# A change to a kernel

A Trainium2 kernel in Tile for eight cores. Each change is traced through the code before it is run; then its result is given, and at the end why.

## The inputs

From the reference program:

~~~python
kernel_name = 'mk_audio_tower_d1_tok_aud1d512_r4_cd9c0c'
~~~

The reference program's inputs, by name, type and shape, before any split over the cores:

~~~text
x: bfloat16 [4, 20000]
L0_tok_W: bfloat16 [48, 128]
L0_tok_b: bfloat16 [128]
L0_tok_effective_scale: bfloat16 [1]
L0_attn_q_real: bfloat16 [128]
L0_attn_q_imag: bfloat16 [128]
L0_attn_k_real: bfloat16 [128]
L0_attn_k_imag: bfloat16 [128]
L0_attn_v_real: bfloat16 [128]
L0_attn_v_imag: bfloat16 [128]
L0_ffn_W_router: bfloat16 [128, 8]
L0_ffn_W1: bfloat16 [8, 128, 512]
L0_ffn_b1: bfloat16 [8, 512]
L0_ffn_W2: bfloat16 [8, 512, 128]
L0_ffn_b2: bfloat16 [8, 128]
~~~

## The kernel

This version passes the check below.

~~~python
import re
import numpy as np
import ml_dtypes
import concourse.bass as bass
from concourse import mybir
F32 = mybir.dt.float32
BF16 = mybir.dt.bfloat16
ALU = mybir.AluOpType
ACT = mybir.ActivationFunctionType
AX = mybir.AxisListType
P = 104
HALF = 416
NK = 832
D = 128
E = 8
EPS = 1e-5
ORDER = """
S00 Z tl mx00 qc hc0 S01 V1 V0 mx01 vc2 S11 hc1 mc0 S30 vc0 mx11 NT0 S10 nc0a mx30 vc1 T00 hc3 mx10 ex00 T01
S20 ex01 mc1 S21 mx20 NT1 hc2 PV0 mx21 nc1a T10 rec0 mc2 T11 ac0 ex10 bs0 ex11 S31 x2_0v ag0 NT2 mx31 ln0 PV1
sd0 nc2v rs0 mc3 rec1 XP0 T21 ac1 xc0a T20 ex21 bs1 lg0 ex20 x2_1v ag1 ra0 F00 ln1 F01 rb0 rc0 PV2 rl00a rd0
rl01a NT3 G00 re0 rec2 F02 rf0 rs1 sd1 ac2 F03 cb0 nc3a G01 rl02a rg0 x2_2 bs2 XP1 ctp0 rl03a st00 T30 ag2 F04
xc1v ctc0 G02 st01 ex30 rl04v F05 G03 ln2 rl05a st02 bp0 lg1 T31 F06 ra1 sd2 ex31 st03 F07 rl06a rb1 XP2 G04
ba0 G05 rl07a rc1 F10 st04 rd1 PV3 xc2a re1 rs2 st05 rl10a lg2 F11 G06 rf1 ra2 cb1 rg1 rl11a F12 rb2 st06 G07
rl12a F20 rc2 rec3 st07 G10 rd2 rl20a F21 ac3 re2 G11 st10 rl21a F22 rf2 bs3 ctp1 G12 st11 cb2 rl22a F13 x2_3v
ctc1 G20 rg2 rl13a st12 F23 ag3 bp1 st20 G21 ln3 rl23v F14 rs3 G13 sd3 st21 rl14a XP3 F15 st13 G22 xc3v rl15a
ba1 F16 G23 st22 rl16a lg3 F30 ra3 G14 st23 rl30a F17 rb3 st14 G15 rc3 rl17a F31 G16 st15 rd3 rl31a ctp2 re3
F32 st16 G17 ctc2 rf3 rl32a F33 rg3 cb3 bp2 st17 G30 rl33a ba2 F24 G31 st30 rl24a F25 G32 st31 rl25a F26 G33
st32 rl26a F27 st33 G24 rl27a ctp3 F34 st24 G25 ctc3 rl34a F35 st25 bp3 G26 rl35a ba3 F36 G34 st26 rl36a F37
G27 st34 rl37a st27 G35 st35 G36 G37 st36 st37
"""
def input_shard_spec():
    return {"x": (("core_a", "core_b"), None)}
def _consts():
    n = np.arange(128)
    th = 2 * np.pi * (np.outer(n, n) % 128) / 128
    c = np.cos(th) / np.sqrt(128)
    s = np.sin(th) / np.sqrt(128)
    return np.concatenate([c, s, -c], axis=1).astype(ml_dtypes.bfloat16)
I32 = mybir.dt.int32
RC1, RC2 = 0.703952253, 2.38924456
def bc(ap, n):
    return bass.AP(ap.tensor, ap.offset, [*ap.ap, [0, n]])
def bc_mid(ap, n):
    a = list(ap.ap)
    return bass.AP(ap.tensor, ap.offset, [a[0], [0, n], *a[1:]])
def kernel(tc, ins, outs):
    nc = tc.nc
    v, sc, te, gp = nc.vector, nc.scalar, nc.tensor, nc.gpsimd
    with (
        tc.sbuf_pool(name="w", bufs=1) as w,
        tc.sbuf_pool(name="work", bufs=4) as wk,
        tc.psum_pool(name="ph", bufs=2) as ph,
        tc.psum_pool(name="py", bufs=2) as py,
        tc.psum_pool(name="pa", bufs=4) as pa,
        tc.manual_schedule(),
    ):
        body(tc, nc, v, sc, te, gp, ins, outs[0], w, wk, ph, py, pa)
def body(tc, nc, v, sc, te, gp, ins, out, w, wk, ph, py, pa):
    x = ins["x"]
    fil_src = {nm: ins["L0_attn_" + nm][:].unsqueeze(1) for nm in
               ["q_real", "k_real", "v_real", "q_imag", "k_imag", "v_imag"]}
    sc.preload_act_table_set("exp_and_others")
    wa = w.tile([128, D], BF16, name="wa")
    v.memset(wa[:], 0.0)
    sc.dma_start(out=wa[48:49, :], in_=ins["L0_tok_b"][:].unsqueeze(0))
    ident = w.tile([128, 128], BF16, name="ident")
    gp.memset(ident[:], 0.0)
    gp.affine_select(out=ident[:], in_=ident[:], compare_op=ALU.not_equal, fill=1.0, base=0,
                     pattern=[[-1, 128]], channel_multiplier=1)
    xr = w.tile([P, 2, 120], BF16, name="xr")
    x_ap = x[:, :]
    nc.sync.dma_start(out=xr[:], in_=bass.AP(x_ap.tensor, x_ap.offset, [[96, P], [9984, 2], [1, 120]]))
    nc.sync.dma_start(out=wa[0:48, :], in_=ins["L0_tok_W"][:, :])
    es = w.tile([P, 1], BF16, name="es")
    gp.dma_start(out=es[:], in_=bass.AP(ins["L0_tok_effective_scale"][:].tensor, 0, [[0, P], [1, 1]]))
    cst = w.tile([128, 384], BF16, name="cst")
    cdr = nc.inline_tensor(_consts(), name="consts_k")
    sc.dma_start(out=cst[:], in_=cdr[:, :])
    cm, sm, ncm = cst[:, 0:128], cst[:, 128:256], cst[:, 256:384]
    filb = w.tile([128, 6], BF16, name="filb")
    for i, nm in enumerate(["q_real", "k_real", "v_real", "q_imag", "k_imag", "v_imag"]):
        eng = (nc.sync, nc.sync, gp, sc, sc, gp)[i]
        eng.dma_start(out=filb[:, i : i + 1], in_=fil_src[nm])
    filf = w.tile([128, 2], F32, name="filf")
    NPE = 3
    iden7 = w.tile([128, 128], BF16, name="iden7")
    gp.affine_select(out=iden7[:], in_=ident[:], compare_op=ALU.not_equal, fill=-1.0, base=-127,
                     pattern=[[0, 128]], channel_multiplier=1)
    w1r = w.tile([128, NPE, 512], BF16, name="w1r")
    w1 = w.tile([128, E, 512], BF16, name="w1")
    w1l = w.tile([127, E - NPE, 512], BF16, name="w1l")
    w2 = w.tile([128, E, 4, D], BF16, name="w2")
    w1_ap = ins["L0_ffn_W1"][:, :, :]
    nc.sync.dma_start(out=w1r[:, 0:1, :], in_=w1_ap[0:1].rearrange("e c h -> c e h"))
    nc.sync.dma_start(out=w1r[:, 1:3, :], in_=w1_ap[1:3].rearrange("e c h -> c e h"))
    for lo, hi in ((3, 5), (5, 8)):
        nc.sync.dma_start(out=w1[0:127, lo:hi, :], in_=w1_ap[lo:hi, 0:127].rearrange("e c h -> c e h"))
        nc.sync.dma_start(
            out=w1l[:, lo - NPE : hi - NPE, :],
            in_=bass.AP(w1_ap.tensor, lo * 65536 + 127 * 512, [[0, 127], [65536, hi - lo], [1, 512]]),
        )
    nc.sync.dma_start(out=w1[127:128, :, :], in_=ins["L0_ffn_b1"][:, :].unsqueeze(0))
    for g in range(4):
        es_ = slice(2 * g, 2 * g + 2)
        nc.sync.dma_start(
            out=w2[:, es_], in_=ins["L0_ffn_W2"][:, :, :][es_].rearrange("e (k p) c -> p e k c", p=128)
        )
    wr = w.tile([128, E], BF16, name="wr")
    gp.dma_start(out=wr[:], in_=ins["L0_ffn_W_router"][:, :])
    wrl = w.tile([128, E], BF16, name="wrl")
    wr_ap = ins["L0_ffn_W_router"][:, :]
    gp.dma_start(out=wrl[:], in_=bass.AP(wr_ap.tensor, 127 * E, [[0, 128], [1, E]]))
    b2 = w.tile([128, D], BF16, name="b2")
    gp.memset(b2[:], 0.0)
    nc.sync.dma_start(out=b2[0:E, :], in_=ins["L0_ffn_b2"][:, :])
    fz = w.tile([128, 512], BF16, name="fz")
    v.memset(fz[:], 0.0)
    segT = w.tile([128, NK], BF16, name="segT")
    v.memset(segT[:].bitcast(F32), float(np.array(0x3F803F80, np.uint32).view(np.float32)))
    pidv = v.partition_id() % 2
    segS = w.tile([128, 896], BF16, name="segS")
    v.memset(segS[:], 0.0)
    bmat = w.tile([128, 49], BF16, name="bmat")
    v.memset(bmat[:], 0.0)
    wv = w.tile([128, D], BF16, name="wv")
    v.memset(wv[:], 0.0)
    vv = w.tile([128, 7, 132], BF16, name="vv")
    v.memset(vv[:, 0:6, 128:129], 1.0)
    v.memset(vv[:, 6, :], 0.0)
    v.memset(vv[0:64, 6, 128:129], 1.0)
    qt = w.tile([128, HALF], BF16, name="qt")
    v.memset(qt[:], 0.0)
    x2 = w.tile([P, 4, D], BF16, name="x2")
    zt = w.tile([P, 4, 128], BF16, name="zt")
    cbt = w.tile([P, 4, 128], BF16, name="cbt")
    v.memset(zt[:], 0.0)
    v.memset(cbt[:], 0.0)
    tie = w.tile([P, E], F32, name="tie")
    epst = w.tile([P, 1], F32, name="epst")
    wt = [None]
    def warm(n, cols=512):
        if wt[0] is None:
            wt[0] = pa.tile([128, 512], F32, name="warm", tag="t")
        for _ in range(n):
            te.matmul(wt[0][:, 0:cols], fz[:, 0:128], fz[:, 0:cols], start=True, stop=True)
    def filler(n):
        f = ph.tile([128, 512], F32, name="fillt", tag="t")
        for _ in range(n):
            te.matmul(f[:], fz[:, 0:128], fz[:], start=True, stop=True)
    warm(3)
    warm(1, 448)
    tt = w.tile([P, 6], F32, name="tt")
    wsum = w.tile([49, 2], F32, name="wsum")
    wmu = w.tile([128, 2], BF16, name="wmu")
    v.memset(wmu[:], 0.0)
    wc = w.tile([49, D], BF16, name="wc")
    for h in range(2):
        ps = ph.tile([48, HALF], BF16, name="pseg", tag="t")
        for j in range(4):
            te.transpose(ps[:, j * P : (j + 1) * P], xr[:, h, 24 * j : 24 * j + 48], ident[0:P, 0:P])
        if h == 0:
            v.tensor_copy(segT[0:48, 0:HALF], ps[:])
        else:
            sc.copy(segT[0:48, HALF:NK], ps[:])
    sc.activation(tt[:, 0:1], es[:], ACT.Tanh)
    warm(1, 304)
    v.tensor_reduce(wsum[:, 0:1], wa[0:49, :], AX.X, ALU.add)
    v.tensor_scalar(wsum[:, 1:2], wsum[:, 0:1], 1.0 / D, None, ALU.mult)
    v.tensor_copy(wmu[0:49, 0:1], wsum[:, 1:2])
    v.tensor_scalar(wc[:], wa[0:49, :], wsum[:, 1:2], None, ALU.subtract)
    gp.tensor_tensor(tt[:, 1:2], tt[:, 0:1], tt[:, 0:1], ALU.mult)
    gp.tensor_scalar(tt[:, 1:2], tt[:, 1:2], 1e-30, None, ALU.max)
    gp.tensor_scalar(tt[:, 5:6], tt[:, 1:2], 1.0 / EPS, None, ALU.mult)
    gp.tensor_scalar(tt[:, 3:4], tt[:, 0:1], 0.0, 2.0, ALU.is_ge, ALU.mult)
    gp.tensor_scalar(tt[:, 3:4], tt[:, 3:4], 1.0, None, ALU.subtract)
    v.tensor_tensor(wmu[0:49, 1:2], wsum[:, 1:2], wmu[0:49, 0:1], ALU.subtract)
    zp = [p_.tile([P, n, D], F32, name=f"zp{i}", tag="t") for i, (p_, n) in enumerate(((ph, 2), (pa, 2), (pa, 1), (pa, 1), (ph, 2)))]
    zs = [(0, 0), (0, 1), (1, 0), (1, 1), (2, 0), (3, 0), (4, 0), (4, 1)]
    st = w.tile([P, 13, 8], F32, name="st")
    SS, U2, MEAN, VAR, EU, Y, A, S_, UN, TH, MM, R, RU = (st[:, i, :] for i in range(13))
    gm = w.tile([P, 3, 8], F32, name="gm")
    gown = w.tile([P, 3, 4], F32, name="gown")
    junk = w.tile([P, 8, D], BF16, name="junk")
    pw = py.tile([128, 49], BF16, name="pwt", tag="t")
    def zmm(o, i):
        te.matmul(o, segT[:, i * P : (i + 1) * P], wa[:], start=True, stop=True)
    for i in range(8):
        zmm(zp[zs[i][0]][:, zs[i][1], :], i)
    te.transpose(pw[:], wc[:], ident[0:49, 0:49])
    bn = w.tile([P, 3, 6], F32, name="bn")
    bq = w.tile([P, 3, 2], F32, name="bq")
    for k in (0, 1, 5, 6, 7):
        sc.activation(junk[:, k, :], zp[zs[k][0]][:, zs[k][1], :], ACT.Square,
                      accum_out=SS[:, k : k + 1])
    for k in range(3):
        v.bn_stats(bn[:, k, :], zp[1 + k // 2][:, k % 2, :])
    wct = w.tile([128, 49], BF16, name="wct")
    bm = bn[:, :, 1:6:3]
    v.scalar_tensor_tensor(bq[:], bm, 64.0, bm, ALU.mult, ALU.mult)
    v.tensor_copy(wct[:], pw[:])
    v.reciprocal(tt[:, 2:3], tt[:, 5:6])
    v.tensor_tensor(bq[:], bq[:], bn[:, :, 2:6:3], ALU.add)
    v.tensor_reduce(SS[:, 2:5], bq[:], AX.X, ALU.add)
    warm(1)
    pcs = py.tile([128, 3, 49], F32, name="pcsw", tag="t")
    mp = py.tile([P, 8, 2], F32, name="mp", tag="t")
    te.matmul(pcs[:, 0, :], cm, wct[:], start=True, stop=True)
    te.matmul(pcs[:, 1, :], sm, wct[:], start=True, stop=True)
    te.matmul(pcs[:, 2, :], ncm, wct[:], start=True, stop=True)
    for i in range(8):
        te.matmul(mp[:, i, :], segT[:, i * P : (i + 1) * P], wmu[:], start=True, stop=True)
    gp.tensor_copy(filf[:], filb[:, 3:5])
    t3 = w.tile([128, 3, 49], F32, name="t3")
    y = w.tile([128, 2, 3, 49], BF16, name="yfil")
    yt = w.tile([128, 2, 3, 98], F32, name="yt")
    sc.copy(t3[:], pcs[:])
    for f in range(2):
        sc.activation(yt[:, 1, f, :], pcs[:, 1:3, :].rearrange("p a b -> p (a b)"), ACT.Identity, scale=filf[:, f : f + 1])
    for fs in (slice(0, 2), slice(2, 3)):
        n = fs.stop - fs.start
        for i, t in enumerate((t3[:, 0:2, :], t3[:, 1:3, :])):
            if i == 1 and n == 2:
                continue
            gp.tensor_tensor(yt[:, i, fs], bc_mid(t.rearrange("p a b -> p (a b)"), n),
                             bc(filb[:, 3 * i + fs.start : 3 * i + fs.stop], 98), ALU.mult)
        gp.tensor_tensor(
            y[:, :, fs].rearrange("p a f n -> p f a n"), yt[:, 0, fs].rearrange("p f (a n) -> p f a n", a=2),
            yt[:, 1, fs].rearrange("p f (a n) -> p f a n", a=2), ALU.add)
    gp.memset(segS[64:65, :], 1.0)
    for e in range(E):
        gp.memset(tie[:, e : e + 1], e * 1e-6)
    gp.memset(epst[:], EPS)
    wrp = w.tile([128, E], BF16, name="wrp")
    gp.tensor_tensor(wrp[:], wr[:], wrl[:], ALU.subtract)
    for e in range(NPE, E):
        gp.tensor_tensor(w1[0:127, e, :], w1[0:127, e, :], w1l[:, e - NPE, :], ALU.subtract)
    def w1pe(e):
        pc = ph.tile([127, 512], F32, name="pw1", tag="t")
        te.matmul(pc[:], iden7[:, 0:127], w1r[:, e, :], start=True, stop=True)
        if e < 2:
            sc.copy(w1[0:127, e, :], pc[:])
        return pc
    w1pe(0)
    warm(2)
    pidt = te.partition_id() % 2
    warm(1)
    v.tensor_scalar(U2, SS, tt[:, 1:2], 1e-30, ALU.mult, ALU.max)
    v.tensor_scalar(Y.bitcast(I32), U2.bitcast(I32), -0.5, 1595932665.0, ALU.mult, ALU.add)
    v.tensor_tensor(A, Y, U2, ALU.mult)
    v.tensor_reduce(MEAN, mp[:], AX.X, ALU.add)
    v.scalar_tensor_tensor(tt[:, 4:5], tt[:, 0:1], -RC1, tt[:, 3:4], ALU.mult, ALU.mult)
    v.tensor_tensor(S_, A, Y, ALU.mult)
    v.tensor_tensor(VAR, MEAN, MEAN, ALU.mult)
    v.scalar_tensor_tensor(UN, S_, RC2, A, ALU.subtract, ALU.mult)
    v.scalar_tensor_tensor(VAR, SS, 1.0 / D, VAR, ALU.mult, ALU.subtract)
    v.tensor_scalar(EU, U2, tt[:, 2:3], None, ALU.mult)
    sc.activation(TH, UN, ACT.Tanh, scale=-RC1)
    sc.preload_act_table_set("natural_log_exp_and_others")
    v.scalar_tensor_tensor(RU, S_, RC2, Y, ALU.subtract, ALU.mult)
    ps = py.tile([128, 2, 49], F32, name="ppq", tag="t")
    te.matmul(ps[:], cm, y[:, 0, 0:2, :], start=True, stop=False)
    te.matmul(ps[:], sm, y[:, 1, 0:2, :], start=False, stop=True)
    pqk = w.tile([128, 2, 49], BF16, name="pqk")
    w1pe(1)
    pw12 = w1pe(2)
    Y2, A2, S2, VM, YM = (w.tile([P, 8], F32, name=f"ch{i}")[:] for i in range(5))
    v.scalar_tensor_tensor(VM, TH, 0.996, VAR, ALU.min, ALU.mult)
    v.tensor_scalar(MM, TH, 0.996, tt[:, 3:4], ALU.min, ALU.mult)
    v.scalar_tensor_tensor(VM, TH, 0.996, VM, ALU.min, ALU.mult)
    v.tensor_tensor(VM, VM, EU, ALU.add)
    v.tensor_copy(pqk[:], ps[:])
    warm(1)
    pbm = py.tile([49, 49], F32, name="pb", tag="t")
    te.matmul(pbm[:], pqk[:, 0, :], pqk[:, 1, :], start=True, stop=True)
    v.tensor_scalar(Y2.bitcast(I32), VM.bitcast(I32), -0.5, 1595932665.0, ALU.mult, ALU.add)
    v.tensor_tensor(A2, Y2, VM, ALU.mult)
    v.scalar_tensor_tensor(YM, Y2, -RC1, MM, ALU.mult, ALU.mult)
    v.tensor_tensor(S2, A2, Y2, ALU.mult)
    G = gm[:, 0, :]
    v.scalar_tensor_tensor(G, RU, tt[:, 4:5], MM, ALU.mult, ALU.mult)
    v.scalar_tensor_tensor(R, S2, RC2, YM, ALU.subtract, ALU.mult)
    v.tensor_scalar(bmat[0:49, :], pbm[:], float(1.0 / np.sqrt(128.0)), None, ALU.mult)
    pwv = pa.tile([49, D], F32, name="pwv", tag="t")
    te.matmul(pwv[:], y[:, 0, 2, :], cm, start=True, stop=False)
    te.matmul(pwv[:], y[:, 1, 2, :], sm, start=False, stop=True)
    pq0 = py.tile([P, 1, 49], F32, name="pq0", tag="t")
    pq = py.tile([P, 3, 49], F32, name="pq", tag="t")
    for j in range(4):
        te.matmul(pq0[:, 0, :] if j == 0 else pq[:, j - 1, :], segT[:, bass.ds(pidt * HALF + j * P, P)], bmat[:], start=True, stop=True)
    big = {}
    def t_Z():
        big["Z"] = ph.tile([P, 4, D], F32, name="zown", tag="t")
        for j in range(4):
            te.matmul(big["Z"][:, j, :], segT[:, bass.ds(pidt * HALF + j * P, P)], wa[:], start=True, stop=True)
    hres = w.tile([P, 4, D], F32, name="hres")
    def t_hc(j):
        sc.activation(hres[:, j, :], big["Z"][:, j, :], ACT.Identity, bias=gown[:, 2, j : j + 1],
                      scale=gown[:, 0, j : j + 1])
    ws = w.tile([P, 2, 4, 49], BF16, name="ws")
    qs = w.tile([P, 4, 49], BF16, name="qs")
    xb = xr[:]
    r4 = R.rearrange("p (h j) -> p h j", h=2)
    sc.copy(ws[:, :, :, 48], r4)
    sc.copy(wv[0:49, :], pwv[:])
    sc.copy(w1[0:127, 2, :], pw12[:])
    v.tensor_tensor(gm[:, 1, :], G, MEAN, ALU.mult)
    rown = r4[:, bass.ds(pidv, 1), :].rearrange("p o j -> p (o j)")
    for h in range(2):
        xwin = bass.AP(xb.tensor, xb.offset + 120 * h, [xb.ap[0], [24, 4], [1, 48]])
        v.tensor_tensor(ws[:, h, :, 0:48], xwin, bc(r4[:, h, :], 48), ALU.mult)
        if h == 0:
            v.tensor_tensor(qs[:, 0:1, :], pq0[:], bc(rown[:, 0:1], 49), ALU.mult)
    v.tensor_tensor(qs[:, 1:4, :], pq[:], bc(rown[:, 1:4], 49), ALU.mult)
    v.tensor_scalar(gm[:, 2, :], gm[:, 1, :], -1.0, None, ALU.mult)
    sg = [pa.tile([49, HALF], BF16, name=f"pseg2{h}", tag="t") for h in range(2)]
    for j in range(4):
        te.transpose(sg[0][:, j * P : (j + 1) * P], ws[:, 0, j, :], ident[0:P, 0:P])
    v.tensor_copy(segS[0:49, 0:HALF], sg[0][:])
    pqt0 = py.tile([49, P], BF16, name="pqt0", tag="t")
    te.transpose(pqt0[:], qs[:, 0, :], ident[0:P, 0:P])
    sc.copy(qt[0:49, 0:P], pqt0[:])
    for j in range(4):
        te.transpose(sg[1][:, j * P : (j + 1) * P], ws[:, 1, j, :], ident[0:P, 0:P])
    sc.copy(segS[0:49, HALF:NK], sg[1][:])
    pqt = pa.tile([49, HALF], BF16, name="pqt", tag="t")
    for j in range(1, 4):
        te.transpose(pqt[:, j * P : (j + 1) * P], qs[:, j, :], ident[0:P, 0:P])
    def t_tl():
        v.tensor_copy(segS[0:49, NK:896], sg[0][:, 0:64])
    v.tensor_copy(gown[:], gm[:].rearrange("p a (h j) -> p a h j", h=2)[:, :, bass.ds(pidv, 1), :]
                  .rearrange("p a o j -> p a (o j)"))
    x2T = w.tile([128, 4, P], BF16, name="x2T")
    acc = w.tile([P, 4, D], F32, name="acc")
    CC = w.tile([P, 4, E], F32, name="cc")
    ct = w.tile([128, 4, P], BF16, name="ct")
    rt = w.tile([P, 4, 4, E], F32, name="rt")
    sm_ = w.tile([P, 4, 16], F32, name="small")
    pt, sb = {}, {}
    def t_qc():
        sc.copy(qt[0:49, P:HALF], pqt[:, P:HALF])
    def t_V(g):
        vp = pt["V", g] = py.tile([128, 4, D], F32, name="vp", tag="t")
        for i in range(4 if g == 0 else 3):
            c = 4 * g + i
            te.matmul(vp[:, i, :], segS[:, c * 128 : (c + 1) * 128], wv[:], start=True, stop=True)
    def t_vc(k):
        if k == 0:
            sc.copy(vv[:, 0:4, 0:D], pt["V", 0][:])
        elif k == 1:
            sc.copy(vv[:, 4:6, 0:D], pt["V", 1][:, 0:2, :])
        else:
            sc.copy(vv[0:64, 6, 0:D], pt["V", 1][0:64, 2, :])
    nmx = w.tile([P, 4, 2], F32, name="nmx")
    def t_S(j, h):
        s = pt["S", j, h] = pa.tile([P, HALF], F32, name="s", tag="t")
        te.matmul(s[:], qt[:, j * P : (j + 1) * P], segS[:, h * HALF : (h + 1) * HALF], start=True, stop=True)
    def t_mx(j, h):
        v.tensor_reduce(nmx[:, j, h : h + 1], pt["S", j, h][:], AX.X, ALU.max, negate=True)
    def t_mc(j):
        v.tensor_tensor(zt[:, j, 64:65], nmx[:, j, 0:1], nmx[:, j, 1:2], ALU.min)
    def t_NT(j):
        nt = pt["NT", j] = pa.tile([128, P], F32, name="nt", tag="t")
        te.matmul(nt[:], zt[:, j, :], ident[0:P, 0:P], start=True, stop=True)
    def copy(eng, o, i):
        if eng == "ACT":
            sc.copy(o, i)
        else:
            v.tensor_copy(o, i)
    def t_nc(j, eng="ACT"):
        copy(eng, qt[64:65, j * P : (j + 1) * P], pt["NT", j][64:65, :])
    def t_T(j, b):
        sT = pt["T", j, b] = pa.tile([128, 4, 128], F32, name="sT", tag="t")
        for i in range(4 - b):
            c = 4 * b + i
            te.matmul(sT[:, i, 0:P], segS[:, c * 128 : (c + 1) * 128], qt[:, j * P : (j + 1) * P],
                      start=True, stop=True)
    def t_ex(j, b):
        if ("pT", j) not in sb:
            sb["pT", j] = wk.tile([128, 7, P], BF16, name="pT")
        sc.activation(sb["pT", j][:, 4 * b : 7 if b else 4, :], pt["T", j, b][:, 0 : 4 - b, 0:P], ACT.Exp)
    def t_PV(j):
        op = pt["PV", j] = pa.tile([P, 129], F32, name="op", tag="t")
        for c in range(7):
            te.matmul(op[:], sb["pT", j][:, c, :], vv[:, c, 0:129], start=c == 0, stop=c == 6)
    def col(j, k, n=1):
        return sm_[:, j, k : k + n]
    def t_rec(j):
        v.reciprocal(col(j, 0), pt["PV", j][:, 128:129])
    def t_ac(j):
        v.scalar_tensor_tensor(acc[:, j, :], pt["PV", j][:, 0:D], col(j, 0), hres[:, j, :], ALU.mult, ALU.add)
    def t_bs(j):
        v.bn_stats(col(j, 1, 6), acc[:, j, :])
    def t_ag(j):
        v.bn_aggr(col(j, 7, 2), col(j, 1, 6))
    def t_ln(j):
        sc.activation(col(j, 9), col(j, 8), ACT.Ln, bias=epst[:, 0:1])
    def t_rs(j):
        sc.activation(col(j, 10), col(j, 9), ACT.Exp, scale=-0.5)
    def t_x2(j, eng="ACT"):
        (v if eng == "DVE" else gp).tensor_copy(x2[:, j, 0:127], acc[:, j, 0:127])
    def t_sd(j):
        sc.activation(x2[:, j, 127:128], col(j, 9), ACT.Exp, scale=0.5)
    def t_XP(j):
        pt["XP", j] = pa.tile([128, P], BF16, name="xp", tag="t")
        te.transpose(pt["XP", j][:], x2[:, j, :], ident[0:P, 0:P])
    def t_xc(j, eng="DVE"):
        copy(eng, x2T[:, j, :], pt["XP", j][:])
    def t_lg(j):
        pt["lg", j] = pa.tile([P, E], F32, name="lg", tag="t")
        te.matmul(pt["lg", j][:], x2T[:, j, :], wrp[:], start=True, stop=True)
    def t_ra(j):
        v.scalar_tensor_tensor(rt[:, j, 0], pt["lg", j][:], col(j, 10), tie[:], ALU.mult, ALU.subtract)
    def t_rb(j):
        v.max(rt[:, j, 1], rt[:, j, 0])
    def t_rc(j):
        v.tensor_scalar(rt[:, j, 2], rt[:, j, 0], rt[:, j, 1, 0:1], None, ALU.subtract)
    def t_rd(j):
        sc.activation(rt[:, j, 2], rt[:, j, 2], ACT.Exp)
    def t_re(j):
        v.scalar_tensor_tensor(rt[:, j, 3], rt[:, j, 0], rt[:, j, 1, 1:2], rt[:, j, 2], ALU.is_ge, ALU.mult,
                               accum_out=col(j, 11))
    def t_rf(j):
        v.reciprocal(col(j, 12), col(j, 11))
    def t_rg(j):
        v.tensor_scalar(CC[:, j], rt[:, j, 3], col(j, 12), col(j, 10), ALU.mult, ALU.mult)
    def t_cb(j):
        gp.tensor_scalar(cbt[:, j, 0:E], rt[:, j, 3], col(j, 12), None, ALU.mult)
    def t_ctp(j):
        pt["ct", j] = pa.tile([128, P], BF16, name="ctp", tag="t")
        te.transpose(pt["ct", j][:], cbt[:, j, :], ident[0:P, 0:P])
    def t_ctc(j):
        sc.copy(ct[:, j, :], pt["ct", j][:])
    def t_bp(j):
        pt["bp", j] = pa.tile([P, D], F32, name="bp", tag="t")
        te.matmul(pt["bp", j][:], ct[:, j, :], b2[:], start=True, stop=True)
    def t_ba(j):
        v.scalar_tensor_tensor(acc[:, j, :], pt["bp", j][:], gown[:, 1, j : j + 1], acc[:, j, :], ALU.add, ALU.add)
    fin = w.tile([P, 4, D], BF16, name="fin")
    def t_F(j, e):
        f = pt["F", j, e] = ph.tile([128, HALF], F32, name="hps", tag="t")
        for k in range(4):
            te.matmul(f[:, k * P : (k + 1) * P], w1[:, e, k * 128 : (k + 1) * 128], x2T[:, j, :],
                      start=True, stop=True)
    def t_rl(j, e, eng="ACT"):
        h = sb["h", j, e] = wk.tile([128, HALF], BF16, name="ht", bufs=4)
        if eng == "ACT":
            sc.activation(h[:], pt["F", j, e][:], ACT.Relu)
        else:
            v.tensor_scalar(h[:], pt["F", j, e][:], 0.0, None, ALU.max)
    def t_G(j, e):
        yp = pt["G", j, e] = py.tile([P, D], F32, name="yp", tag="t")
        for k in range(4):
            te.matmul(yp[:], sb["h", j, e][:, k * P : (k + 1) * P], w2[:, e, k, :], start=k == 0, stop=k == 3)
    def t_st(j, e):
        v.scalar_tensor_tensor(fin[:, j, :] if e == E - 1 else acc[:, j, :], pt["G", j, e][:],
                               CC[:, j, e : e + 1], acc[:, j, :], ALU.mult, ALU.add)
    tasks = dict(
        hc=t_hc, Z=t_Z, tl=t_tl, qc=t_qc, V=t_V, vc=t_vc, S=t_S, mx=t_mx, mc=t_mc, NT=t_NT, nc=t_nc, T=t_T, ex=t_ex, PV=t_PV,
        rec=t_rec, ac=t_ac, bs=t_bs, ag=t_ag, ln=t_ln, rs=t_rs, sd=t_sd, x2_=t_x2, XP=t_XP, xc=t_xc, lg=t_lg, ra=t_ra,
        rb=t_rb, rc=t_rc, rd=t_rd, re=t_re, rf=t_rf, rg=t_rg, cb=t_cb, ctp=t_ctp, ctc=t_ctc, bp=t_bp, ba=t_ba,
        F=t_F, rl=t_rl, G=t_G, st=t_st,
    )
    every = w.tile([P, 8, 4, D], BF16, name="every")
    o = out[:, :, :].rearrange("b (h p j) d -> p (b h) j d", h=2, j=4)
    with tc.collective(replica_groups=[list(range(8))], shared_outs=[every[:]], sems=4) as cc:
        recv = cc.sems
        done = set()
        for word in ORDER.split():
            name, args, eng = re.fullmatch(r"([A-Za-z]+(?:2_)?)(\d*)([av]?)", word).groups()
            kw = {"eng": {"a": "ACT", "v": "DVE"}[eng]} if eng else {}
            if name == "W":
                filler(int(args))
                continue
            tasks[name](*(int(c) for c in args), **kw)
            if name == "st" and args[1] == "7":
                j = int(args[0])
                inc = cc.remote_dma_broadcast_einops(
                    every[:, :, j, :], fin[:, j, :], remote_sem=recv[j], repeat="R p f -> S p R f"
                )
                cc.wait_inc(recv[j], inc, acquire=[every[:, :, j, :]])
                done.add(j)
                if j ^ 1 in done:
                    k = j & 2
                    nc.sync.dma_start(out=o[:, :, k : k + 2, :], in_=every[:, :, k : k + 2, :])
~~~

## The check

Each version is built for the chip and then run in the instruction-level simulator with its race detector on. The run must end, and the outputs must be finite and agree with the reference within bounds. A version can fail by a data race, a semaphore race, a deadlock, NaN or inf, wrong values, a read of memory that it has not written, or a refusal by the build. The simulator fills memory that was never written with NaN and refuses most reads of bytes that still belong to an earlier tile. Tile gives a tile its slot at its first write; tiles of one tag take their slots in the order in which the code first writes them, while other ready work may be reordered; a deadlock over slots is found when the kernel is built.

## Change 1, to the kernel above

~~~diff
--- before.py
+++ after.py
@@ -17,7 +17,7 @@
 ORDER = """
 S00 Z tl mx00 qc hc0 S01 V1 V0 mx01 vc2 S11 hc1 mc0 S30 vc0 mx11 NT0 S10 nc0a mx30 vc1 T00 hc3 mx10 ex00 T01
 S20 ex01 mc1 S21 mx20 NT1 hc2 PV0 mx21 nc1a T10 rec0 mc2 T11 ac0 ex10 bs0 ex11 S31 x2_0v ag0 NT2 mx31 ln0 PV1
-sd0 nc2v rs0 mc3 rec1 XP0 T21 ac1 xc0a T20 ex21 bs1 lg0 ex20 x2_1v ag1 ra0 F00 ln1 F01 rb0 rc0 PV2 rl00a rd0
+sd0 nc2v rs0 rec1 XP0 T21 ac1 xc0a mc3 T20 ex21 bs1 lg0 ex20 x2_1v ag1 ra0 F00 ln1 F01 rb0 rc0 PV2 rl00a rd0
 rl01a NT3 G00 re0 rec2 F02 rf0 rs1 sd1 ac2 F03 cb0 nc3a G01 rl02a rg0 x2_2 bs2 XP1 ctp0 rl03a st00 T30 ag2 F04
 xc1v ctc0 G02 st01 ex30 rl04v F05 G03 ln2 rl05a st02 bp0 lg1 T31 F06 ra1 sd2 ex31 st03 F07 rl06a rb1 XP2 G04
 ba0 G05 rl07a rc1 F10 st04 rd1 PV3 xc2a re1 rs2 st05 rl10a lg2 F11 G06 rf1 ra2 cb1 rg1 rl11a F12 rb2 st06 G07
~~~

### Trace

1. The diff has one hunk, in the `ORDER` string. The word `mc3` leaves its place between `rs0` and `rec1` and comes back between `xc0a` and `T20`. It touches `t_mc(3)`, a Vector instruction that reads `nmx[:, 3, 0:1]` and `nmx[:, 3, 1:2]` and writes `zt[:, 3, 64:65]`. No PSUM tile, tag, semaphore or shape is altered.

2. Words that `mc3` now follows instead of precedes: `rec1 XP0 T21 ac1 xc0a`. By engine: `rec1` is Vector, `XP0` is TensorE (a transpose into a `pa` tile), `T21` is TensorE, `ac1` is Vector, `xc0a` is Scalar. On Vector the order changes from mc3, rec1, ac1 to rec1, ac1, mc3. The streams of the other engines are unchanged.

3. Are the inputs of `mc3` written before it? `t_mx` writes `nmx[:, j, h : h + 1]`. `mx30` stands in the first line of `ORDER` after `nc0a`, and `mx31` stands after `NT2`, before `ln0 PV1`. Both precede the old and the new place. Both are Vector instructions, as is `mc3`. The Vector page says that a same-engine read-after-write needs a semaphore; the tile dependency tracking records it from the access history, and the distance from `mx31` has grown, not shrunk. The read is covered.

4. Who reads `zt[:, 3, 64:65]`? `t_NT(3)` does `te.matmul(nt[:], zt[:, j, :], ident[0:P, 0:P], ...)`. `NT3` stands two lines on, after `rl01a`. Between the new place and it come `T20 ex21 bs1 lg0 ex20 x2_1v ag1 ra0 F00 ln1 F01 rb0 rc0 PV2 rl00a rd0 rl01a`. The write is still traced before the read, so the dependency runs in the right direction. Had the move crossed `NT3`, the matmul would have read the zero of `v.memset(zt[:], 0.0)`; it does not cross it.

5. Does any other `NT` read the moved column? `NT0`, `NT1` and `NT2` take `zt[:, 0, :]`, `zt[:, 1, :]` and `zt[:, 2, :]`, disjoint columns of one SBUF tile. `NT2` precedes the old place. If dependencies were kept coarsely for the whole tile, `mc3` would wait for `NT2` in both versions.

6. Can the slots of `pa` (tag "t", bufs=4) form a cycle? `mc3` writes no `pa` tile and reads none; the `s` tiles are released by `mx30` and `mx31`, which do not move. The first-write order in `pa` here is S31, NT2, PV1, XP0, T21, T20, lg0, PV2, NT3. XP0 takes the fifth place after S31 if counted with neighbours: T11, S31, NT2, PV1 are the four before XP0, and T11 is released by `ex11`. For T21, S31 is released by `mx31`, earlier on Vector. For T20, NT2 is released by `nc2v`, also earlier on Vector. For lg0, PV1 is released by `rec1` and `ac1`. For PV2, XP0 is released by `xc0a`. NT3 comes next.

7. Could the new Vector order block one of those? Before, `rec1` stood behind `mc3`; now `mc3` stands behind `rec1` and `ac1`. `rec1` waits for `PV1`, which TensorE issues before XP0 and which needs `ex10` and `ex11`, both earlier on Scalar. `ac1` needs `rec1` and `hres[:, 1, :]` from `hc1`, long before. Neither waits on anything that needs `mc3`. The only consumer of `mc3` is `NT3`, which TensorE reaches after `PV2` and `F01`. Everything points forward in `ORDER`, so no cycle arises.

8. Slot of NT3: after XP0 come T21, T20, lg0, PV2, NT3, so T21 is the fourth before NT3, released by `ex21`, on Scalar before `rd0`. `mc3` has no part in this.

9. Does the Vector neighbourhood raise the hang of two SBUF inputs in different quadrants? `mc3` has inputs `nmx[:, 3, 0:1]` and `nmx[:, 3, 1:2]`, both starting at partition 0, and `ac1` has `hres` and `col(1, 0)` at partition 0. `bs1` follows from partition 0 as well. No such pair appears.

10. Values: `mc3` computes the minimum of the same two columns, and nothing writes `nmx[:, 3, :]` or column 64 of `zt[:, 3, :]` between the places. `bs1` still reads `acc[:, 1, :]` after `ac1`, with one instruction more between. The arithmetic is identical, and the collective block at the end sees the same `st` order.

11. Weighing: the change delays one small Vector operation by two Vector instructions. The riskiest access is `NT3`'s read of `zt[:, 3, 64:65]`, closed by `NT3` standing after `rl01a`, well behind the new place. No fault was met, and a pass is the forecast.

Verdict before the run: it passes the check (chance of passing: 96 in 100).

### Result

The version passed the check.

## Why change 1 passed

A near version read memory that it had not written, or went out of bounds:

~~~text
concourse.bass_interp.WorkerFailure: Worker process crashed during simulation: 1 (exit code 1), 2 (exit code 1), 3 (exit code 1), 4 (exit code 1), 5 (exit code 1), 6 (exit code 1), 7 (exit code 1), 8 (exit code 1)
Worker 1 raised RuntimeError: Attempt to read data for sbuf tensor nmx_395 (id: 63) accessed memory that's uninitialized
(The other workers' errors are in this exception's `raised`, and on stderr.)
~~~

From that version to this one:

~~~diff
--- before.py
+++ after.py
@@ -17,6 +17,6 @@
 ORDER = """
 S00 Z tl mx00 qc hc0 S01 V1 V0 mx01 vc2 S11 hc1 mc0 S30 vc0 mx11 NT0 S10 nc0a mx30 vc1 T00 hc3 mx10 ex00 T01
-S20 ex01 mc1 S21 mx20 NT1 hc2 PV0 mx21 nc1a T10 rec0 mc2 T11 ac0 ex10 bs0 ex11 S31 x2_0v ag0 NT2 ln0 PV1 sd0
-nc2v rs0 mc3 rec1 mx31 XP0 T21 ac1 xc0a T20 ex21 bs1 lg0 ex20 x2_1v ag1 ra0 F00 ln1 F01 rb0 rc0 PV2 rl00a rd0
+S20 ex01 mc1 S21 mx20 NT1 hc2 PV0 mx21 nc1a T10 rec0 mc2 T11 ac0 ex10 bs0 ex11 S31 x2_0v ag0 NT2 mx31 ln0 PV1
+sd0 nc2v rs0 rec1 XP0 T21 ac1 xc0a mc3 T20 ex21 bs1 lg0 ex20 x2_1v ag1 ra0 F00 ln1 F01 rb0 rc0 PV2 rl00a rd0
 rl01a NT3 G00 re0 rec2 F02 rf0 rs1 sd1 ac2 F03 cb0 nc3a G01 rl02a rg0 x2_2 bs2 XP1 ctp0 rl03a st00 T30 ag2 F04
 xc1v ctc0 G02 st01 ex30 rl04v F05 G03 ln2 rl05a st02 bp0 lg1 T31 F06 ra1 sd2 ex31 st03 F07 rl06a rb1 XP2 G04
~~~

The place that could break is `mc3`'s read. `t_mc(3)` reads `nmx[:, 3, 0:1]` and `nmx[:, 3, 1:2]`, and `t_mx` is the only writer of those columns. In this version `mx30` stands in the first line of `ORDER`, and `mx31` stands in `S31 x2_0v ag0 NT2 mx31 ln0 PV1`. The moved `mc3` comes later, in `ac1 xc0a mc3 T20`. Both writers are therefore traced before the read, and Tile can order the read behind them.

On the other side, `NT3` reads `zt[:, 3, :]` after `rl01a`, which is still behind `mc3`, so it does not take the zero of `v.memset(zt[:], 0.0)`.

The near version has `rs0 mc3 rec1 mx31 XP0`. There `mc3` is traced while `nmx[:, 3, 1:2]` has no writer. A dependency that Tile takes from the access history can only point to an access already in the code, so nothing holds the read back. Its run stopped on `sbuf tensor nmx_395`, "accessed memory that's uninitialized". The message names the tensor but not the reader. The code settles it: only `t_mc` reads `nmx`, and every `mc` but `mc3` follows its two `mx` words.

The deciding rule comes from the code's trace order together with the check's refusal of a read of memory that was not written.

On a chip. No chip run of this version is shown, and a pass in the simulator leaves that open.

The trace in hindsight. The forecast was right. Step 3 decided it, by placing `mx30` and `mx31` ahead of `mc3`; step 4 closed the reader's side.

Two counts are false. Step 4: "`NT3` stands two lines on" is wrong, since `NT3` stands on the very next line of `ORDER`, after `rl01a`. Step 6: "XP0 takes the fifth place after S31" is wrong, since the order S31, NT2, PV1, XP0 makes it the third after S31. T11 is still among the four before XP0, as that step goes on to say, and the later pairs recount correctly.

The pass settles that the build found no slot cycle and that the values hold in the simulator. No step rested on left-out lines.

To carry over. When a word in a hand-written schedule is moved, check that every writer of the values it is to read stands earlier in the code, and that the first reader of what it writes still stands later.
